# Delta-rule linear attention followed by a top-2 mixture-of-experts feed-forward layer

A Trainium2 kernel in raw Bass, and a series of changes to it. Each change is traced through the code, then its result is given.

The first phase runs attention over 16 steps and scatters each token's row into expert slots in `xs_d`. The second phase runs 16 units, one per batch and expert: the sync queue loads weights and slots into the buffer half of the unit's parity, the PE runs `hidden`, `flip` and `down`, ACT and DVE form the gated hidden values, and the Pool engine scatters the results into `y_d` by the row indices that `rows` computes. While the second batch's units run, the first batch's 8 tiles are loaded by `load_c`, combined and normalised on the DVE and stored by `store_c`; the second batch's tiles follow. Nothing is ordered automatically: every crossing between engines or DMA queues is a count on a semaphore, and in the second phase most waits are written as functions of the unit number n or the tile number c.

## The inputs

The reference program's inputs, by name, type and shape:

~~~text
L0_attn_x: float32 [2, 2048, 128]
L0_attn_Wq: float32 [128, 512]
L0_attn_Wk: float32 [128, 512]
L0_attn_Wv: float32 [128, 128]
L0_attn_Wb: float32 [128, 4]
L0_attn_Wg: float32 [128, 128]
L0_attn_Wo: float32 [128, 128]
L0_attn_norm_w: float32 [32]
L0_ffn_gate_w: float32 [8, 128]
L0_ffn_w1: float32 [8, 128, 448]
L0_ffn_w2: float32 [8, 448, 128]
L0_ffn_w3: float32 [8, 128, 448]
~~~

## The kernel

This version passes the check below. Parts that the changes do not touch are left out, as marked.

~~~python
from contextlib import ExitStack
import numpy as np
import concourse.bass as bass
from concourse import mybir
F32 = mybir.dt.float32
BF16 = mybir.dt.bfloat16
I32 = mybir.dt.int32
U32 = mybir.dt.uint32
ALU = mybir.AluOpType
ACT = mybir.ActivationFunctionType
AX = mybir.AxisListType
P = 128
B, S, D = 2, 2048, 128
H, DK, DV = 4, 128, 32
E, F, TOPK = 8, 448, 2
CAP = int(S * TOPK / E * 1.25)
FC, FW = 4, F // 4
NT = B * S // P
NP = NT // B
U = B * H
ROWS = B * E * CAP
SPARE = 4 * P
CT = CAP // P
HALF = CAP // 2
W = D + 1
RES = TOPK * S
NC = NT // 2
EPS = 1e-5
SCALE = DK ** -0.5
BLK = 16 * 32 + 16
VW = H * DV + H
ZEROS = 16 * (ROWS + B * RES) // P // 8
W_LOADS = 16 * (6 + H)
LOOP0, LOOP1 = 2, NP - 2
def wait(eng, sem, value):
    if isinstance(value, int) and value <= 0:
        return
    eng.wait_ge(sem, value)
def apart(eng):
    eng.nop(nofuse=True)
class Link:
    def __init__(self, eng, sem):
        self.eng, self.sem, self.n, self.off = eng, sem, 0, 0
    def __call__(self, ins):
        ins.then_inc(self.sem, 1)
        self.n += 1
        self.eng.wait_ge(self.sem, self.n + self.off)
    def enter(self, step, per_step):
        self.start, self.per, self.off = self.n, per_step, step * per_step
    def leave(self, steps):
        assert self.n - self.start == self.per, (self.n - self.start, self.per)
        self.n, self.off = self.start + self.per * steps, 0
def bc(ap, axis, n):
    shape = list(ap.shape)
    shape.insert(axis, n)
    return ap.unsqueeze(axis).to_broadcast(shape)
def build(nc, x, xT, Wq, Wk, Wvb, Wg, Wo, norm_w, gateT, w1, w2, w3, out):
    xs_d = nc.dram_tensor("slots_in", (ROWS + SPARE, W), F32, kind="Internal").ap()
    y_d = [nc.dram_tensor(f"results{b}", (RES + 2 * CAP, D), F32, kind="Internal").ap() for b in range(B)]
    x1_d = nc.dram_tensor("x1_store", (NT * P, D), F32, kind="Internal").ap()
    ad_d = nc.dram_tensor("a_diag", (U * 4, 2 * BLK), F32, kind="Internal").ap()
    xi_d = nc.dram_tensor("inv16", (2, U * P, 16), F32, kind="Internal").ap()
    def tile_of(rows, t):
        return rows.rearrange("(b t p) d -> p b t d", b=B, p=P)[:, :, bass.ds(t, 1), :].rearrange("p b o d -> p b (o d)")
    ctx = ExitStack()
    with ctx:
        def sb(name, shape, dt=F32):
            return ctx.enter_context(nc.sbuf_tensor(name, shape, dt))
        def sem(name):
            return ctx.enter_context(nc.semaphore(name))
        ps = ctx.enter_context(nc.psum_tensor("ps", [P, 8, 512], F32))
        ident = sb("ident", [P, P])
        strict = sb("strict", [P, P])
        upper = sb("upper", [P, P])
        tri = sb("tri", [P, P], BF16)
        ones = sb("ones", [P, P], BF16)
        iota8 = sb("iota8", [P, E])
        pidx = sb("pidx", [P, 1], I32)
        pbit = sb("pbit", [P, 1], I32)
        pcol = sb("pcol", [P, 1])
        low = sb("low", [P, 1])
        high = sb("high", [P, 1])
        spare = sb("spare", [P, 4])
        shift = sb("shift", [P, 4])
        id16 = sb("id16", [64, 16, 16])
        heads = sb("heads", [P, P])
        eps = sb("eps", [P, 1])
        one = sb("one", [P, 1])
        zeros = sb("zeros", [P, 8 * W])
        ids = sb("ids", [P, NP, B, TOPK])
        spare_y = sb("spare_y", [P, 2, CT])
        mask16 = sb("mask16", [P, P])
        mask32 = sb("mask32", [P, P])
        wq = sb("wq", [P, H * DK])
        wk = sb("wk", [P, H * DK])
        wvb = sb("wvb", [P, VW])
        wg = sb("wg", [P, H * DV])
        wo0 = sb("wo0", [P, D])
        wo = sb("wo", [P, D])
        nw = sb("nw", [P, 1])
        gt = sb("gt", [P, E])
        xTs = sb("xTs", [P, 2, 2 * P])
        xk = sb("xk", [P, 2, 2, D])
        KT = sb("KT", [P, 2, H, 2 * P])
        QT = sb("QT", [P, 2, H, 2 * P])
        K = sb("K", [P, 2, 2, H * DK])
        A = sb("A", [P, 2, U, P])
        PT = sb("PT", [P, 2, U, P])
        V = sb("V", [P, 2, H * DV])
        G = sb("G", [P, 2 * P])
        Vp = sb("Vp", [P, 2, U, DV])
        silu = sb("silu", [P, 2, 2 * P])
        c2 = sb("c2", [P, 2, U])
        ss = sb("ss", [P, U])
        ssp = sb("ssp", [P, U])
        rr = sb("rr", [P, U])
        lnk = sb("lnk", [P, U])
        rk = sb("rk", [P, U])
        br = sb("br", [P, U])
        eb = sb("eb", [P, 2, H])
        bden = sb("bden", [P, U])
        beta = sb("beta", [P, U])
        eg = sb("eg", [P, 2 * P])
        lsg = sb("lsg", [P, 2 * P])
        sg = sb("sg", [P, 2 * P])
        junk = sb("junk", [P, U, P])
        ab = sb("ab", [64, 16, 16])
# ... lines 128 to 139 left out
        TT = sb("TT", [P, U, P])
        St = sb("St", [P, U, DV])
        tmp = sb("tmp", [P, U, DV])
        R = sb("R", [P, U, DV])
# ... lines 144 to 166 left out
        M = sb("M", [P, 2, E], BF16)
# ... lines 168 to 182 left out
        w2s = sb("w2s", [FW, 2, FC, D])
        xe = sb("xe", [P, 2, CT, W])
        xeT = sb("xeT", [P, 2, CAP])
        hs = sb("hs", [FW, 2, HALF])
        hb = sb("hb", [FW, 2, FC, CAP])
        ye = sb("ye", [P, 2, CT, D])
        filled_s = sb("filled_s", [P, CT])
        row_m = sb("row_m", [P, CT])
        row_k = sb("row_k", [P, CT])
        row_f = sb("row_f", [P, CT])
        row = sb("row", [P, 2, CT], U32)
        yc = sb("yc", [P, 2, TOPK, 2, D])
        x1c = sb("x1c", [P, 2, 2, D])
# ... lines 196 to 259 left out
        row_ready = sem("row_ready")
        y_back = [sem("y_back0"), sem("y_back1")]
        yc_ld = [sem("yc_ld0"), sem("yc_ld1")]
        x1c_ld = [sem("x1c_ld0"), sem("x1c_ld1")]
# ... lines 264 to 267 left out
        block = ctx.enter_context(nc.Block())
        def phase_a(eng, step, link=None, per_body=0):
            step(-1, 1, True, False, False)
            step(0, 0, True, True, False)
            step(1, 1, True, True, True)
            with eng.Fori(0, (LOOP1 - LOOP0) // 2) as i:
                if link:
                    link.enter(i, per_body)
# ... lines 276 to 283 left out
        def _(sp):
# ... lines 285 to 288 left out
            def load_xT(r, par):
                wait(sp, filled, 12 * (r - 2) + 10)
                sp.dma_start(xTs[:, par, :].rearrange("d (b p) -> d b p", b=B),
                             xT.rearrange("d (b t p) -> d b t p", b=B, p=P)[:, :, bass.ds(r, 1), :]
                             .rearrange("d b o p -> d b (o p)")).then_inc(xT_ld[par], 16)
            blocks = ad_d.rearrange("b (k x) -> (b k) x", x=BLK)[:, 0:512].rearrange("b (r c) -> b r c", c=32)[:, :, 0:16]
            def step(p, par, s1, main, outq):
# ... lines 296 to 304 left out
                if isinstance(p, int) and p == 0:
                    for y in y_d:
                        for k in range(RES // P // 8):
                            sp.dma_start(y[k * 8 * P:(k + 1) * 8 * P, :].rearrange("(p r) d -> p (r d)", p=P),
                                         zeros[:, 0:8 * D]).then_inc(zero_st, 16)
# ... lines 310 to 331 left out
            phase_a(sp, step)
            xs_n = xs_d[0:ROWS, :].rearrange("(n p i) d -> n p i d", p=P, i=CT)
            def load_weights(n, e, par):
                wait(sp, h_mm, 8 * (n - 1))
                sp.dma_start(w1s[:, par, :], w1[bass.ds(e, 1)].rearrange("o p f -> p (o f)")).then_inc(ew_ld[par], 16)
                sp.dma_start(w3s[:, par, :], w3[bass.ds(e, 1)].rearrange("o p f -> p (o f)")).then_inc(ew_ld[par], 16)
                wait(sp, y_mm, n - 1)
                sp.dma_start(w2s[:, par], w2[bass.ds(e, 1)].rearrange("o (c p) d -> p (o c) d", p=FW)).then_inc(ew_ld[par], 16)
            def load_slots(n, par):
                wait(sp, xeT_mm, n - 1)
                wait(sp, row_ready, n - 1)
                sp.dma_start(xe[:, par], xs_n[bass.ds(n, 1)].rearrange("o p i d -> p (o i) d")).then_inc(xe_ld[par], 16)
            def load_unit(n, e, par):
                load_weights(n, e, par)
                load_slots(n, par)
            def load_c(b, i, par):
                c = b * (NC // B) + i
                wait(sp, cve_ready, c - 1)
                sp.dma_start(x1c[:, par], x1_d.rearrange("(t p) d -> p t d", p=P)
                             [:, bass.ds(2 * c, 2), :]).then_inc(x1c_ld[par], 16)
                for k in range(TOPK):
                    sp.dma_start(yc[:, par, k], y_d[b][k * S:(k + 1) * S, :].rearrange("(t p) d -> p t d", p=P)
                                 [:, bass.ds(2 * i, 2), :]).then_inc(yc_ld[par], 16)
            def store_c(c, par):
                sp.wait_ge(yo_ready, c + 1)
                sp.dma_start(out.rearrange("(t p) d -> p t d", p=P)[:, bass.ds(2 * c, 2), :],
                             yo[:, par]).then_inc(out_st[par], 16)
            load_weights(0, 0, 0)
            load_weights(1, 1, 1)
            sp.wait_ge(scat[0], 64 * (NP // 2))
            sp.wait_ge(scat[1], 64 * (NP // 2))
            sp.wait_ge(x1_st[0], 16 * (NP // 2))
            sp.wait_ge(x1_st[1], 16 * (NP // 2))
            load_slots(0, 0)
            load_slots(1, 1)
            with sp.Fori(0, E // 2 - 1) as i:
                for par in range(2):
                    load_unit(2 * i + par + 2, 2 * i + par + 2, par)
            load_unit(E, 0, 0)
            load_unit(E + 1, 1, 1)
            sp.wait_ge(y_back[0], 16 * CT * E // 2)
            sp.wait_ge(y_back[1], 16 * CT * E // 2)
            load_c(0, 0, 0)
            load_c(0, 1, 1)
            load_unit(E + 2, 2, 0)
            load_c(0, 2, 0)
            load_unit(E + 3, 3, 1)
            store_c(0, 0)
            with sp.Fori(1, E // 2 - 1) as i:
                for par in range(2):
                    load_c(0, 2 * i + par + 1, 1 - par)
                    load_unit(E + 2 * i + par + 2, 2 * i + par + 2, par)
                    store_c(2 * i + par - 1, 1 - par)
            load_c(0, E - 1, 1)
            store_c(E - 3, 1)
            store_c(E - 2, 0)
            sp.wait_ge(y_back[0], 16 * CT * E)
            sp.wait_ge(y_back[1], 16 * CT * E)
            load_c(1, 0, 0)
            load_c(1, 1, 1)
            store_c(E - 1, 1)
            with sp.Fori(0, E // 2 - 1) as i:
                for par in range(2):
                    load_c(1, 2 * i + par + 2, par)
                    store_c(E + 2 * i + par, par)
            for par in range(2):
                store_c(NC - 2 + par, par)
            for par in range(2):
                sp.wait_ge(out_st[par], 16 * NC // 2)
        @block.tensor
        def _(pe):
            mm = nc.tensor.matmul
            fill_bank = [g % 3 for g in range(12)]
            ZB, WB, CB, OB, MB = 3, 4, 5, 6, 7
            pe.wait_ge(w_ld, W_LOADS)
            pe.wait_ge(consts_pool, 5)
            def act_free(q, n):
                wait(pe, freed_act, 8 * q + n)
            def dve_free(q, n):
                wait(pe, freed_dve, 4 * q + n)
            def kt(q, par, g):
                if g == 0:
                    pe.wait_ge(xT_ld[par], 8 * q + 16 - 8 * par)
                    act_free(q - 1, 8)
                else:
                    dve_free(q - 1, 3)
                for k in range(2):
                    h = 2 * g + k
                    last = mm(ps[:, fill_bank[g], 256 * k:256 * k + 256], wk[:, DK * h:DK * h + DK], xTs[:, par, :],
                              start=True, stop=True)
                last.then_inc(filled, 1)
            def k_tok(q, par, j):
                if j == 0:
                    dve_free(q - 1, 4)
                else:
                    act_free(q, 1)
                mm(ps[:, fill_bank[2 + j], :], xTs[:, par, P * j:P * j + P], wk[:, :],
                   start=True, stop=True).then_inc(filled, 1)
            def vb(q, par):
                act_free(q, 2)
                for j in range(2):
                    last = mm(ps[:, fill_bank[4], VW * j:VW * j + VW], xTs[:, par, P * j:P * j + P], wvb[:],
                              start=True, stop=True)
                last.then_inc(filled, 1)
            def kk(q, par, j):
                act_free(q, 3 + j)
                for h in range(H):
                    kc = KT[:, par, h, P * j:P * j + P]
                    last = mm(ps[:, fill_bank[5 + j], P * h:P * h + P], kc, kc, start=True, stop=True)
                last.then_inc(filled, 1)
            def gate_t(q, par):
                act_free(q, 5)
                mm(ps[:, fill_bank[7], 0:2 * P], wg[:], xTs[:, par, :], start=True, stop=True).then_inc(filled, 1)
            def qt(q, par, g):
                dve_free(q, 1 + g)
                for k in range(2):
                    h = 2 * g + k
                    last = mm(ps[:, fill_bank[8 + g], 256 * k:256 * k + 256], wq[:, DK * h:DK * h + DK], xTs[:, par, :],
                              start=True, stop=True)
                last.then_inc(filled, 1)
            def kq(q, par, j):
                if j == 0:
                    act_free(q, 8)
                for h in range(H):
                    last = mm(ps[:, fill_bank[10 + j], P * h:P * h + P], KT[:, par, h, P * j:P * j + P],
                              QT[:, par, h, P * j:P * j + P], start=True, stop=True)
                last.then_inc(filled, 1)
# ... lines 459 to 515 left out
            def qs(p, par):
                wait(pe, o_ready, p)
                for u in range(U):
                    j, h = u // H, u % H
                    mm(ps[DV * h:DV * h + DV, OB, P * j:P * j + P], St[:, u, :], QT[:, par, h, P * j:P * j + P],
                       start=(j == 0), stop=False, skip_group_check=True)
            def t_r(p):
                pe.wait_ge(r_ready, p + 1)
                pe.wait_ge(lvl_act, 3 * p + 3)
                for u in range(U):
                    last = mm(ps[:, CB, 256 + DV * u:256 + DV * u + DV], TT[:, u, :], R[:, u, :], start=True, stop=True)
                last.then_inc(chain_mm, 1)
# ... lines 528 to 541 left out
            def o_sums(q):
                pe.wait_ge(osq_ready, q + 1)
                wait(pe, slot_ready, q)
                mm(ps[:, MB, 0:2 * P], heads[:], osq[:], start=True, stop=True).then_inc(out_mm, 1)
            def o_proj(q):
                pe.wait_ge(og_ready, q + 1)
                pe.wait_ge(wo_ready, 1)
                for j in range(2):
                    last = mm(ps[:, MB, P * j:P * j + P], og[:, P * j:P * j + P], wo[:], start=True, stop=True)
                last.then_inc(out_mm, 1)
            def x1_t(q, par):
                pe.wait_ge(x1_ready, q + 1)
                for j in range(2):
                    last = nc.tensor.transpose(ps[:, MB, P * j:P * j + P], x1[:, par, j, 0, 0:D], ident[:])
                last.then_inc(out_mm, 1)
            def logits(q):
                pe.wait_ge(x1T_ready, q + 1)
                for j in range(2):
                    last = mm(ps[:, MB, E * j:E * j + E], x1T[:, P * j:P * j + P], gt[:], start=True, stop=True)
                last.then_inc(out_mm, 1)
# ... lines 562 to 623 left out
            def flip(n, par):
                pe.wait_ge(xe_ld[par], 8 * n + 16 - 8 * par)
                wait(pe, xeT_ready, 2 * n)
                for i in range(CT):
                    last = nc.tensor.transpose(ps[:, i // 4, P * (i % 4):P * (i % 4) + P], xe[:, par, i, 0:D], ident[:])
                last.then_inc(xeT_mm, 1)
            def hidden(n, par):
# ... lines 631 to 641 left out
            def down(n, par):
                pe.wait_ge(h_ready, 8 * n + 8)
                wait(pe, ye_ready, n)
                for i in range(CT):
                    for c in range(FC):
                        last = mm(ps[:, 6 + i // 4, P * (i % 4):P * (i % 4) + P], hb[:, par, c, P * i:P * i + P],
                                  w2s[:, par, c, :], start=(c == 0), stop=(c == FC - 1))
                last.then_inc(y_mm, 1)
            pe.wait_ge(slot_ready, NP)
            def unit(n, par):
                hidden(n, par)
                flip(n + 1, 1 - par)
                down(n, par)
            flip(0, 0)
            for par in range(2):
                unit(par, par)
            with pe.Fori(1, B * E // 2 - 1) as i:
                for par in range(2):
                    unit(2 * i + par, par)
# ... lines 661 to 666 left out
        def _(act):
# ... lines 668 to 671 left out
            ZB, WB, CB, OB, MB = 3, 4, 5, 6, 7
            def rsqrt(out_ap, ln_ap, in_ap):
                link(af(ln_ap, in_ap, ACT.Ln))
                return af(out_ap, ln_ap, ACT.Exp, scale=-0.5)
# ... lines 676 to 685 left out
            def vb_out(q):
                act.wait_ge(filled, 12 * q + 5)
                wait(act, gate_ready, 2 * q)
                both = ps[:, fill_bank[4], 0:2 * VW].rearrange("p (j c) -> p j c", j=2)
                af(eb[:], both[:, :, H * DV:], ACT.Exp, scale=-1.0)
                af(V[:], both[:, :, 0:H * DV], ACT.Copy).then_inc(freed_act, 1)
# ... lines 692 to 699 left out
            def q_out(q, par, g):
                act.wait_ge(filled, 12 * q + 9 + g)
                af(QT[:, par, 2 * g:2 * g + 2, :], ps[:, fill_bank[8 + g], :].rearrange("p (h t) -> p h t", h=2),
                   ACT.Copy, scale=SCALE).then_inc(freed_act, 1)
            def delta(p):
                act.wait_ge(chain_mm, 4 * p + 2)
                af(dl[:].rearrange("p u d -> p (u d)"), ps[:, CB, 256:512], ACT.Copy).then_inc(d_ready, 1)
            def o_out(p, par):
                act.wait_ge(chain_mm, 4 * p + 4)
                wait(act, og_ready, p)
                af(o[:], ps[:, OB, 0:2 * P], ACT.Copy).then_inc(o_ready, 1)
            def kt_out(q, par, g):
                act.wait_ge(filled, 12 * q + g + 1)
                if g == 0:
                    wait(act, chain_mm, 4 * (q - 2) + 1)
                af(KT[:, par, 2 * g:2 * g + 2, :], ps[:, fill_bank[g], :].rearrange("p (h t) -> p h t", h=2),
                   ACT.Copy).then_inc(freed_act, 1)
            def k_norm(q):
                act.wait_ge(ssp_ready, q + 1)
                rsqrt(rk[:], lnk[:], ssp[:]).then_inc(rk_ready, 1)
            def o_norm(p):
                act.wait_ge(out_mm, 5 * p + 1)
                link(af(oln[:], ps[:, MB, 0:2 * P], ACT.Ln, scale=1.0 / DV, bias=eps[:]))
                af(orms[:], oln[:], ACT.Exp, scale=-0.5).then_inc(orms_ready, 1)
# ... lines 724 to 741 left out
            def z128_out(p):
                act.wait_ge(lvl_mm, 6 * p + 5)
                af(z128[:], ps[0:64, ZB, :].rearrange("p (u c) -> p u c", u=U), ACT.Copy).then_inc(lvl_act, 1)
            def t_out(p):
                act.wait_ge(lvl_mm, 6 * p + 6)
                af(TT[0:64, :, 64:128], ps[0:64, WB, :].rearrange("p (u c) -> p u c", u=U), ACT.Copy,
                   scale=-1.0).then_inc(lvl_act, 1)
            def x1_rstd(p):
                act.wait_ge(ve_ready, p + 1)
                rsqrt(rstd[:], vl[:], ve[:]).then_inc(rstd_ready, 1)
            def x1T_out(p):
                act.wait_ge(out_mm, 5 * p + 3)
                af(x1T[:], ps[:, MB, 0:256], ACT.Copy).then_inc(x1T_ready, 1)
            def softmax(p):
                act.wait_ge(nm_ready, p + 1)
                for j in range(2):
                    last = af(e8[:, j, :], v8[:, j, :], ACT.Exp, bias=nm[:, j:j + 1], accum_out=es[:, j:j + 1])
                last.then_inc(e8_ready, 1)
# ... lines 760 to 795 left out
            def turn(n, par):
                act.wait_ge(xeT_mm, n + 1)
                wait(act, h_mm, 8 * (n - 1))
                af(xeT[:, par, 0:512], ps[:, 0, :], ACT.Copy).then_inc(xeT_ready, 1)
                af(xeT[:, par, 512:CAP], ps[:, 1, 0:CAP - 512], ACT.Copy).then_inc(xeT_ready, 1)
            def gate(n, s):
                act.wait_ge(h_mm, 8 * n + s + 1)
                wait(act, h_ready, 8 * n + s - 1)
                af(hs[:, s % 2, :], ps[0:FW, 2 + s % 2, 0:HALF], ACT.Silu).then_inc(hs_ready, 1)
            def y_out(n, par):
                act.wait_ge(y_mm, n + 1)
                wait(act, y_back[par], CT * (8 * n - 8 * par))
                af(ye[:, par, 0:4, :], ps[:, 6, :].rearrange("p (i d) -> p i d", i=4), ACT.Copy)
                af(ye[:, par, 4, :], ps[:, 7, 0:P], ACT.Copy).then_inc(ye_ready, 1)
# ... lines 810 to 817 left out
            y_out(1, 1)
            with act.Fori(1, B * E // 2 - 1) as i:
                for par in range(2):
                    n = 2 * i + par
                    for s in range(8):
                        gate(n, s)
                    turn(n + 1, 1 - par)
                    y_out(n, par)
            for s in range(8):
                gate(B * E - 2, s)
            turn(B * E - 1, 1)
            y_out(B * E - 2, 0)
            for s in range(8):
                gate(B * E - 1, s)
            y_out(B * E - 1, 1)
        @block.vector
        def _(dve):
            link = Link(dve, link_dve)
            v = nc.vector
            fill_bank = [g % 3 for g in range(12)]
            ZB, WB, CB, OB, MB = 3, 4, 5, 6, 7
            for t in (TT, x64, xh, z64, St, carry):
                v.memset(t[:], 0.0)
            v.memset(eps[:], EPS)
            v.memset(one[:], 1.0)
            v.memset(minus_half[:], -0.5)
            dve.wait_ge(consts_pool, 6)
            link(v.tensor_scalar(pbit[:], pidx[:], 16, None, ALU.bitwise_and))
            link(v.tensor_copy(pcol[:], pbit[:]))
            link(v.tensor_scalar(high[:], pcol[:], 1.0 / 16, None, ALU.mult))
            link(v.tensor_scalar(low[:], high[:], -1.0, 1.0, ALU.mult, ALU.add))
            link(v.tensor_copy(pcol[:], pidx[:]))
            for k in range(4):
                link(v.tensor_scalar(spare[:, k:k + 1], pcol[:], float(ROWS + P * k), None, ALU.add))
                link(v.tensor_scalar(shift[:, k:k + 1], spare[:, k:k + 1], -1.0, float(k // TOPK * E * CAP - 1),
                                     ALU.mult, ALU.add))
            for k in range(2 * CT):
                v.tensor_scalar(spare_y[:, k // CT, k % CT:k % CT + 1], pcol[:], float(RES + P * k), None, ALU.add)
            v.tensor_copy(tri[:], upper[:])
            link(v.memset(ones[:], 1.0))
            v.tensor_copy(M[:, 0, :], tri[:, 0:E]).then_inc(consts_dve, 1)
            dve.wait_ge(w_ld, W_LOADS)
            v.tensor_scalar(wo[:], wo0[:], nw[:], None, ALU.mult).then_inc(wo_ready, 1)
            def spread(p):
                dve.wait_ge(xi_ld, 16 * p + 16)
                v.tensor_tensor(x16d[:].rearrange("p u (b c) -> p u b c", c=16), bc(xi[:, 0], 2, 8),
                                bc(mask16[:].rearrange("p (b c) -> p b c", c=16), 1, U), ALU.mult)
                v.tensor_scalar(x32T[:, :, 0:16], xi[:, 1], low[:], None, ALU.mult).then_inc(prep, 1)
            def factors(q, par):
                dve.wait_ge(freed_act, 8 * q + 4)
                v.tensor_scalar(ssp[:], ss[:], 1e-12, None, ALU.add).then_inc(ssp_ready, 1)
                dve.wait_ge(ssp_ready, q + 1)
                v.reciprocal(rr[:], ssp[:])
                dve.wait_ge(freed_act, 8 * q + 5)
                link(v.tensor_scalar(bden[:], eb[:].rearrange("p j h -> p (j h)"), 1.0, None, ALU.add))
                link(v.reciprocal(beta[:], bden[:]))
                v.tensor_tensor(c2[:, par, :], beta[:], rr[:], ALU.mult)
                dve.wait_ge(rk_ready, q + 1)
                v.tensor_tensor(br[:], beta[:], rk[:], ALU.mult).then_inc(br_ready, 1)
                dve.wait_ge(br_ready, q + 1)
            def z32_out(p):
                dve.wait_ge(lvl_mm, 6 * p + 1)
                v.tensor_copy(z32[:], ps[:, ZB, 0:128].rearrange("p (u c) -> p u c", u=U)).then_inc(lvl_dve, 1)
            def x32_out(p):
                dve.wait_ge(lvl_mm, 6 * p + 2)
                link(v.scalar_tensor_tensor(out=x32T[:, :, 16:32], in0=xi[:, 1], scalar=high[:],
                                            in1=ps[:, WB, 0:128].rearrange("p (u c) -> p u c", u=U),
                                            op0=ALU.mult, op1=ALU.subtract))
                v.transpose(x32[:].rearrange("p u c -> p (u c)"),
                            x32T[:].rearrange("p u c -> p (u c)")).then_inc(lvl_dve, 1)
            def z64_out(p):
                dve.wait_ge(lvl_mm, 6 * p + 3)
                for m in range(2):
                    s = slice(64 * m, 64 * m + 32)
                    last = v.tensor_copy(z64[s], ps[s, ZB, 0:256].rearrange("p (u c) -> p u c", u=U))
                last.then_inc(lvl_dve, 1)
            def t64_out(p):
                dve.wait_ge(lvl_mm, 6 * p + 4)
                dve.wait_ge(lvl_act, 3 * p + 1)
                for m in (1, 0):
                    s = slice(64 * m, 64 * m + 32)
                    last = v.tensor_scalar(TT[s, :, 64 * m + 32:64 * m + 64],
                                           ps[s, WB, 0:256].rearrange("p (u c) -> p u c", u=U), -1.0, None, ALU.mult)
                link(last)
                for u in range(U):
                    last = v.transpose(x64[32:64, u, 0:32], TT[0:32, u, 32:64])
                last.then_inc(lvl_dve, 1)
            def residual(p, par):
                dve.wait_ge(out_mm, 5 * p + 2)
                dve.wait_ge(xk_ld[par], 8 * p + 16 - 8 * par)
                v.tensor_tensor(r1[:], ps[:, MB, 0:256].rearrange("p (j d) -> p j d", j=2), xk[:, par],
                                ALU.add).then_inc(r1_ready, 1)
                dve.wait_ge(r1_ready, p + 1)
                moments(r1).then_inc(ve_ready, 1)
# ... lines 912 to 947 left out
            def moments(src):
# ... lines 949 to 954 left out
                link(last)
                return v.tensor_scalar(ve[:], mv[:, :, 1], EPS, None, ALU.add)
            def lower(q, par, j):
                dve.wait_ge(filled, 12 * q + 6 + j)
# ... lines 959 to 973 left out
            def chain_r(p, par):
                dve.wait_ge(chain_mm, 4 * p + 1)
                link(v.tensor_tensor(tmp[:], ps[:, CB, 0:256].rearrange("p (u d) -> p u d", u=U),
                                     bc(c2[:, par, :], 2, DV), ALU.mult))
                dve.wait_ge(gate_ready, 2 * p + 2)
                v.tensor_tensor(R[:], Vp[:, par], tmp[:], ALU.subtract).then_inc(r_ready, 1)
            def chain_s(p):
                dve.wait_ge(chain_mm, 4 * p + 3)
                v.tensor_tensor(St[:], St[:], ps[:, CB, 0:256].rearrange("p (u d) -> p u d", u=U),
                                ALU.add).then_inc(s_ready, 1)
            def route(q):
                dve.wait_ge(out_mm, 5 * q + 4)
# ... lines 986 to 991 left out
                for j in range(2):
                    last = v.max_index(i8[:, j, :], v8[:, j, :], lg[:, j, :])
                v.tensor_scalar(nm[:], v8[:, :, 0], -1.0, None, ALU.mult).then_inc(nm_ready, 1)
                dve.wait_ge(nm_ready, q + 1)
                link(v.tensor_copy(idxf[:], i8[:, :, 0:TOPK]))
                link(v.tensor_tensor(oh[:].rearrange("p j k e -> p (j k) e"), bc(iota8[:], 1, 4),
                                     bc(idxf[:].rearrange("p j k -> p (j k)"), 2, E), ALU.is_equal))
                v.tensor_tensor(M[:], oh[:, :, 0, :], oh[:, :, 1, :], ALU.add).then_inc(M_ready, 1)
            def place(q, par):
                dve.wait_ge(out_mm, 5 * q + 5)
                link(v.tensor_tensor(cc[:], ps[:, MB, 0:B * E].rearrange("p (j e) -> p j e", j=B), carry[:], ALU.add))
                v.tensor_tensor(carry[:], ps[:, MB, B * E:2 * B * E].rearrange("p (j e) -> p j e", j=B), carry[:], ALU.add)
                for j in range(2):
                    last = v.tensor_tensor(pr[:, j], oh[:, j], bc(cc[:, j, :], 1, TOPK), ALU.mult)
                link(last)
                link(v.tensor_reduce(cnt[:], pr[:].rearrange("p j k e -> p (j k) e"), AX.X, ALU.add))
                v.tensor_scalar(valid[:], cnt[:], float(CAP), None, ALU.is_le)
                link(v.scalar_tensor_tensor(out=sl[:], in0=idxf[:].rearrange("p j k -> p (j k)"), scalar=float(CAP),
                                            in1=cnt[:], op0=ALU.mult, op1=ALU.add))
                link(v.tensor_tensor(sd[:], sl[:], shift[:], ALU.add))
                link(v.tensor_tensor(sv[:], sd[:], valid[:], ALU.mult))
                link(v.tensor_tensor(slf[:], sv[:], spare[:], ALU.add))
                wait(dve, scat[par], 4 * (8 * q - 8 * par))
                v.tensor_copy(slot[:, par, :], slf[:])
                dve.wait_ge(e8_ready, q + 1)
                link(v.reciprocal(rs[:], es[:]))
                link(v.tensor_tensor(wv[:], e8[:, :, 0:TOPK], bc(rs[:], 2, TOPK), ALU.mult))
                v.tensor_tensor(gates[:, bass.ds(4 * q, 4)], wv[:].rearrange("p j k -> p (j k)"), valid[:],
                                ALU.mult).then_inc(slot_ready, 1)
            phase_a(dve, step, link, DVE_LINKS)
            def gated(n, par, s):
                dve.wait_ge(hs_ready, 8 * n + s + 1)
                if s == 0:
                    wait(dve, y_mm, n - 1)
                c, g = s // 2, s % 2
                v.tensor_tensor(hb[:, par, c, HALF * g:HALF * g + HALF], ps[0:FW, 4 + g, 0:HALF], hs[:, g, :],
                                ALU.mult).then_inc(h_ready, 1)
            def rows(n, par):
                dve.wait_ge(xe_ld[par], 8 * n + 16 - 8 * par)
                v.tensor_scalar(filled_s[:], xe[:, par, :, D], 0.0, None, ALU.is_gt)
                link(v.scalar_tensor_tensor(out=row_m[:], in0=xe[:, par, :, D], scalar=-1.0, in1=spare_y[:, par],
                                            op0=ALU.add, op1=ALU.subtract))
                link(v.tensor_tensor(row_k[:], row_m[:], filled_s[:], ALU.mult))
                link(v.tensor_tensor(row_f[:], row_k[:], spare_y[:, par], ALU.add))
                wait(dve, y_back[par], CT * (8 * n - 8 * par))
                v.tensor_copy(row[:, par, :], row_f[:]).then_inc(row_ready, 1)
            def unit(n, par):
                rows(n, par)
                for s in range(8):
                    gated(n, par, s)
            def combine(b, i, par):
                c = b * (NC // B) + i
                dve.wait_ge(yc_ld[par], 2 * (8 * c + 16 - 8 * par))
                dve.wait_ge(x1c_ld[par], 8 * c + 16 - 8 * par)
                for j in range(2):
                    last = v.scalar_tensor_tensor(out=ya[:, j, :], in0=yc[:, par, 0, j, :],
                                                  scalar=gates[:, bass.ds(8 * i + 4 * j + 2 * b, 1)],
                                                  in1=x1c[:, par, j, :], op0=ALU.mult, op1=ALU.add)
                link(last)
                for j in range(2):
                    last = v.scalar_tensor_tensor(out=yb[:, j, :], in0=yc[:, par, 1, j, :],
                                                  scalar=gates[:, bass.ds(8 * i + 4 * j + 2 * b + 1, 1)],
                                                  in1=ya[:, j, :], op0=ALU.mult, op1=ALU.add)
                link(last)
                moments(yb).then_inc(cve_ready, 1)
            def normed(c, par):
                dve.wait_ge(crstd_ready, c + 1)
                wait(dve, out_st[par], 8 * c - 8 * par)
                for j in range(2):
                    last = v.tensor_scalar(yo[:, par, j, :], yb[:, j, :], mv[:, j, 0:1], rstd_c[:, j:j + 1],
                                           ALU.subtract, ALU.mult)
                last.then_inc(yo_ready, 1)
            unit(0, 0)
            unit(1, 1)
            with dve.Fori(1, E // 2) as i:
                link.enter(i - 1, 6)
                for par in range(2):
                    unit(2 * i + par, par)
            link.leave(E // 2 - 1)
            unit(E, 0)
# ... lines 1072 to 1074 left out
            combine(0, 1, 1)
            with dve.Fori(1, E // 2) as i:
                link.enter(i - 1, 14)
                for par in range(2):
# ... lines 1079 to 1085 left out
            combine(1, 1, 1)
            with dve.Fori(1, E // 2) as i:
                link.enter(i - 1, 8)
                for par in range(2):
# ... lines 1090 to 1094 left out
        def _(pool):
            link = Link(pool, link_pool)
            g = nc.gpsimd
            g.memset(zeros[:], 0.0).then_inc(consts_pool, 1)
# ... lines 1099 to 1132 left out
            def solve(q):
                wait(pool, xi_st, 16 * q)
                apart(pool)
                link(g.tensor_copy(xs[:, 0], id16[:]))
                pool.wait_ge(ab_ld, 16 * q + 16)
                for j in range(15):
                    n = 15 - j
                    pr_ = prod[:, 0:n * (j + 1)].rearrange("p (i c) -> p i c", c=j + 1)
                    link(g.tensor_tensor(pr_, bc(ab[:, j + 1:, j], 2, j + 1), bc(xs[:, 0, j, 0:j + 1], 1, n), ALU.mult))
                    link(g.tensor_tensor(xs[:, 0, j + 1:, 0:j + 1], xs[:, 0, j + 1:, 0:j + 1], pr_, ALU.subtract))
                apart(pool)
                g.tensor_copy(xs[:, 1], xs[:, 0].rearrange("p r c -> p c r")).then_inc(solved, 1)
            def squares(p):
                pool.wait_ge(o_ready, p + 1)
                g.tensor_tensor(osq[:], o[:], o[:], ALU.mult).then_inc(osq_ready, 1)
            def gated_out(p, par):
                pool.wait_ge(orms_ready, p + 1)
                link(g.tensor_tensor(on[:], o[:], orms[:], ALU.mult))
                wait(pool, out_mm, 5 * (p - 1) + 2)
                g.tensor_tensor(og[:], on[:], silu[:, par], ALU.mult).then_inc(og_ready, 1)
            def joins(q, par):
                pool.wait_ge(freed_dve, 4 * q + 2)
                wait(pool, lvl_mm, 6 * (q - 1) + 1)
                g.tensor_tensor(m32[:], A[:, par], bc(mask32[:], 1, U), ALU.mult).then_inc(m32_ready, 1)
            def scatter(p, par):
                pool.wait_ge(slot_ready, p + 1)
                if isinstance(p, int) and p == 0:
                    pool.wait_ge(zero_st, ZEROS)
                apart(pool)
                for j in range(2):
                    for k in range(TOPK):
                        at = slot[:, par, 2 * j + k:2 * j + k + 1]
                        g.indirect_dma_start(out=xs_d[:, :], out_offset=bass.IndirectOffsetOnAxis(ap=at, axis=0),
                                             in_=x1[:, par, j, k, :], in_offset=None).then_inc(scat[par], 16)
            def silu_v(q, par):
                pool.wait_ge(sg_ready, q + 1)
                g.tensor_tensor(silu[:, par], G[:], sg[:], ALU.mult).then_inc(gate_ready, 1)
                pool.wait_ge(br_ready, q + 1)
                wait(pool, r_ready, q - 1)
                g.tensor_tensor(Vp[:, par], V[:].rearrange("p j (h d) -> p (j h) d", h=H), bc(br[:], 2, DV),
                                ALU.mult).then_inc(gate_ready, 1)
            def step(p, par, s1, main, outq):
                q, npar, o_ = p + 1, 1 - par, p - 1
                if outq:
                    squares(o_)
                    gated_out(o_, npar)
                if s1:
                    joins(q, npar)
                    solve(q)
                if outq:
                    scatter(o_, npar)
                if s1:
                    silu_v(q, npar)
            phase_a(pool, step, link, POOL_LINKS)
            def send_back(b, n, par):
                pool.wait_ge(row_ready, n + 1)
                pool.wait_ge(ye_ready, n + 1)
                wait(pool, y_back[par], CT * (8 * n - 8 * par))
                apart(pool)
                for i in range(CT):
                    g.indirect_dma_start(out=y_d[b][:, :], in_=ye[:, par, i, :], in_offset=None,
                                         out_offset=bass.IndirectOffsetOnAxis(ap=row[:, par, i:i + 1], axis=0)
                                         ).then_inc(y_back[par], 16)
            def c_rstd(c):
                pool.wait_ge(cve_ready, c + 1)
                g.tensor_tensor(rstd_c[:], ve[:], minus_half[:], ALU.pow).then_inc(crstd_ready, 1)
            send_back(0, 0, 0)
            send_back(0, 1, 1)
            with pool.Fori(1, E // 2) as i:
                for par in range(2):
                    send_back(0, 2 * i + par, par)
            with pool.Fori(0, E // 2) as i:
                for par in range(2):
                    send_back(1, E + 2 * i + par, par)
                    c_rstd(2 * i + par)
            with pool.Fori(0, E // 2) as i:
                for par in range(2):
                    c_rstd(E + 2 * i + par)
ACT_LINKS = 8
DVE_LINKS = 40
POOL_LINKS = 64
def kernel(L0_attn_x, L0_attn_Wq, L0_attn_Wk, L0_attn_Wv, L0_attn_Wb, L0_attn_Wg, L0_attn_Wo, L0_attn_norm_w,
           L0_ffn_gate_w, L0_ffn_w1, L0_ffn_w2, L0_ffn_w3):
    import concourse.bacc as bacc
    from concourse.bass_utils import run_bass_kernel_spmd
    x = np.ascontiguousarray(L0_attn_x).reshape(B * S, D)
    arrays = {
        "x": x, "xT": np.ascontiguousarray(x.T),
        "Wq": np.ascontiguousarray(L0_attn_Wq), "Wk": np.ascontiguousarray(L0_attn_Wk),
        "Wvb": np.ascontiguousarray(np.concatenate([np.asarray(L0_attn_Wv), np.asarray(L0_attn_Wb)], axis=1)),
        "Wg": np.ascontiguousarray(L0_attn_Wg),
        "Wo": np.ascontiguousarray(L0_attn_Wo),
        "norm_w": np.ascontiguousarray(L0_attn_norm_w),
        "gateT": np.ascontiguousarray(np.asarray(L0_ffn_gate_w).T),
        "w1": np.ascontiguousarray(L0_ffn_w1), "w2": np.ascontiguousarray(L0_ffn_w2),
        "w3": np.ascontiguousarray(L0_ffn_w3),
    }
    nc = bacc.Bacc("TRN2", target_bir_lowering=False, num_devices=1)
    args = [nc.dram_tensor(n, a.shape, F32, kind="ExternalInput").ap() for n, a in arrays.items()]
    out = nc.dram_tensor("result", (B * S, D), F32, kind="ExternalOutput").ap()
    build(nc, *args, out)
    r = run_bass_kernel_spmd(nc, [arrays], core_ids=[0])
    return r.results[0]["result"].reshape(B, S, D)
~~~

## The check

Each version is built for the chip and then run in the instruction-level simulator with its race detector on. The run must end, and the outputs must be finite and agree with the reference within bounds. A version can fail by a data race (a PSUM bank conflict among them), a semaphore race, a deadlock, NaN or inf, wrong values, a read of memory that it has not written, or a refusal by the build. The simulator fills memory that was never written with NaN and refuses most reads of bytes that still belong to an earlier tile.

## Change 1, to the kernel above

~~~diff
--- before.py
+++ after.py
@@ -369,13 +369,12 @@
                     load_unit(2 * i + par + 2, 2 * i + par + 2, par)
             load_unit(E, 0, 0)
             load_unit(E + 1, 1, 1)
+            load_unit(E + 2, 2, 0)
             sp.wait_ge(y_back[0], 16 * CT * E // 2)
             sp.wait_ge(y_back[1], 16 * CT * E // 2)
             load_c(0, 0, 0)
+            load_unit(E + 3, 3, 1)
             load_c(0, 1, 1)
-            load_unit(E + 2, 2, 0)
-            load_c(0, 2, 0)
-            load_unit(E + 3, 3, 1)
             store_c(0, 0)
             with sp.Fori(1, E // 2 - 1) as i:
                 for par in range(2):
~~~

The change issues `load_unit(E + 2, 2, 0)` before the `y_back` waits and `load_unit(E + 3, 3, 1)` between the first two `load_c` calls, and removes `load_c(0, 2, 0)`. Two things are to be checked: whether the waits inside the moved `load_unit` calls can be met without a later sync-queue transfer, and whether every `combine` gets its load and its counts of `yc_ld` and `x1c_ld`.

`load_unit(E + 2, 2, 0)` asks for `h_mm` >= 72 and for `y_mm`, `xeT_mm` and `row_ready` >= 9, all raised by units up to 8. The PE's `unit` puts `flip(9, 1)` ahead of `down(8, 0)`. `load_unit(E + 3, 3, 1)` asks for 80 and 10, and `flip(10, 0)` stands ahead of `down(9, 1)`. Units 8, 9 and 10 are all requested earlier on the sync queue, so these waits lean on no slot or weight load issued later.

For tile 2, `combine` has c = 2 and par = 0 and waits for `yc_ld[0]` >= 2 * 32 = 64. `load_c(0, 0, 0)` supplies two transfers of 16, which is 32. The loop's `load_c(0, 2 * i + par + 1, 1 - par)` begins with tile 3 in slot 1 and goes on to tile 4 in slot 0. No call loads tile 2.

`load_c(0, 4, 0)` waits for `cve_ready` >= 3 before it transfers anything. Combines 0 and 1 have raised it to 2, and the third increment belongs to tile 2's combine. The DVE waits for `yc_ld[0]`, which only the sync queue raises, and the sync queue waits for that combine.

Verdict: it deadlocks.

Result: the version deadlocked.

~~~text
DeadlockException: Deadlock detected!
simulate(): machine quiescent with 14 timeline(s) still parked — deadlock:
  Core 0: DVE waits for SP, SP waits for DVE.
  The program has branches, so an instruction said to be still to come may never run.
  Core 0: DVE is stuck at I-4383 (EventSemaphore, just before kernel.py:1046): yc_ld0 (Sem168) is 32 and must be >= 64. SP I-440 (DMACopy, kernel.py:353) would add 16, but comes 2 instructions after I-5751, where SP is stuck; 5 more instructions would add to it.
  Core 0: SP is stuck at I-5751 (FusedRegOps, just before kernel.py:350): cve_ready (Sem172) is 2 and must be >= 3. DVE I-4427 (TensorScalarPtr, kernel.py:955) would add 1, but comes 18 instructions after I-4383, where DVE is stuck; 5 more instructions would add to it.
[cut]
~~~

## Change 2, to the kernel above

~~~diff
--- before.py
+++ after.py
@@ -369,22 +369,21 @@
                     load_unit(2 * i + par + 2, 2 * i + par + 2, par)
             load_unit(E, 0, 0)
             load_unit(E + 1, 1, 1)
+            load_unit(E + 2, 2, 0)
             sp.wait_ge(y_back[0], 16 * CT * E // 2)
             sp.wait_ge(y_back[1], 16 * CT * E // 2)
             load_c(0, 0, 0)
+            load_unit(E + 3, 3, 1)
             load_c(0, 1, 1)
-            load_unit(E + 2, 2, 0)
-            load_c(0, 2, 0)
-            load_unit(E + 3, 3, 1)
             store_c(0, 0)
             with sp.Fori(1, E // 2 - 1) as i:
                 for par in range(2):
-                    load_c(0, 2 * i + par + 1, 1 - par)
                     load_unit(E + 2 * i + par + 2, 2 * i + par + 2, par)
+                    load_c(0, 2 * i + par, par)
                     store_c(2 * i + par - 1, 1 - par)
-            load_c(0, E - 1, 1)
-            store_c(E - 3, 1)
-            store_c(E - 2, 0)
+            for par in range(2):
+                load_c(0, E - 2 + par, par)
+                store_c(E - 3 + par, 1 - par)
             sp.wait_ge(y_back[0], 16 * CT * E)
             sp.wait_ge(y_back[1], 16 * CT * E)
             load_c(1, 0, 0)
@@ -1187,7 +1186,6 @@
             def send_back(b, n, par):
                 pool.wait_ge(row_ready, n + 1)
                 pool.wait_ge(ye_ready, n + 1)
-                wait(pool, y_back[par], CT * (8 * n - 8 * par))
                 apart(pool)
                 for i in range(CT):
                     g.indirect_dma_start(out=y_d[b][:, :], in_=ye[:, par, i, :], in_offset=None,
~~~

The change reorders the sync queue's second-batch unit loads against `load_c` and `store_c`, loading combine tiles 2 to 7 one step later, and removes the `y_back[par]` wait from `send_back`. Two things are to be checked: whether the new order loads every unit and tile once without a cycle of waits, and whether same-parity scatters into `y_d` stay ordered through `ye_ready` and `row_ready`.

`load_unit` covers units 8 to 11, then 12 to 15 in the loop. `load_c(0, ...)` covers tiles 0 and 1, then 2 to 5, then 6 and 7; `store_c` covers 0, 1 to 4, 5, 6 and the kept 7. Unit m + 10 waits for `y_mm` >= m + 9, so for `down` of unit m + 8; the flip ahead of that reads unit m + 9, already requested. The DVE's peeled steps run from `unit(E, 0)` to `combine(0, 1, 1)`: a step opens with its unit and closes with its combine. Unit m + 8 thus stands behind combine m - 1, whose tile was issued earlier. `load_c` of tile m waits for `cve_ready` >= m - 1, the slot's previous combine. `store_c` of m - 1 needs that combine and, through `c_rstd`, unit m + 7; `normed` of m - 1 also waits through `out_st` for store m - 3, issued before unit m + 9. No wait points forward.

`send_back` waits for `row_ready` and `ye_ready` >= n + 1. Before raising these, `rows` and `y_out` wait for `y_back[par]` to reach 80 per earlier unit of that parity, which is five scatters of 16 each. Same-parity scatters stay ordered.

Verdict: it passes the check.

Result: the version passed the check.

## Change 3, on top of change 2

~~~diff
--- before.py
+++ after.py
@@ -56,7 +56,7 @@
     return ap.unsqueeze(axis).to_broadcast(shape)
 def build(nc, x, xT, Wq, Wk, Wvb, Wg, Wo, norm_w, gateT, w1, w2, w3, out):
     xs_d = nc.dram_tensor("slots_in", (ROWS + SPARE, W), F32, kind="Internal").ap()
-    y_d = [nc.dram_tensor(f"results{b}", (RES + 2 * CAP, D), F32, kind="Internal").ap() for b in range(B)]
+    y_d = [nc.dram_tensor(f"results{b}", (RES + CAP, D), F32, kind="Internal").ap() for b in range(B)]
     x1_d = nc.dram_tensor("x1_store", (NT * P, D), F32, kind="Internal").ap()
     ad_d = nc.dram_tensor("a_diag", (U * 4, 2 * BLK), F32, kind="Internal").ap()
     xi_d = nc.dram_tensor("inv16", (2, U * P, 16), F32, kind="Internal").ap()
@@ -88,7 +88,7 @@
         one = sb("one", [P, 1])
         zeros = sb("zeros", [P, 8 * W])
         ids = sb("ids", [P, NP, B, TOPK])
-        spare_y = sb("spare_y", [P, 2, CT])
+        spare_y = sb("spare_y", [P, CT])
         mask16 = sb("mask16", [P, P])
         mask32 = sb("mask32", [P, P])
         wq = sb("wq", [P, H * DK])
@@ -850,8 +850,8 @@
                 link(v.tensor_scalar(spare[:, k:k + 1], pcol[:], float(ROWS + P * k), None, ALU.add))
                 link(v.tensor_scalar(shift[:, k:k + 1], spare[:, k:k + 1], -1.0, float(k // TOPK * E * CAP - 1),
                                      ALU.mult, ALU.add))
-            for k in range(2 * CT):
-                v.tensor_scalar(spare_y[:, k // CT, k % CT:k % CT + 1], pcol[:], float(RES + P * k), None, ALU.add)
+            for k in range(CT):
+                v.tensor_scalar(spare_y[:, k:k + 1], pcol[:], float(RES + P * k), None, ALU.add)
             v.tensor_copy(tri[:], upper[:])
             link(v.memset(ones[:], 1.0))
             v.tensor_copy(M[:, 0, :], tri[:, 0:E]).then_inc(consts_dve, 1)
@@ -1028,10 +1028,10 @@
             def rows(n, par):
                 dve.wait_ge(xe_ld[par], 8 * n + 16 - 8 * par)
                 v.tensor_scalar(filled_s[:], xe[:, par, :, D], 0.0, None, ALU.is_gt)
-                link(v.scalar_tensor_tensor(out=row_m[:], in0=xe[:, par, :, D], scalar=-1.0, in1=spare_y[:, par],
+                link(v.scalar_tensor_tensor(out=row_m[:], in0=xe[:, par, :, D], scalar=-1.0, in1=spare_y[:],
                                             op0=ALU.add, op1=ALU.subtract))
                 link(v.tensor_tensor(row_k[:], row_m[:], filled_s[:], ALU.mult))
-                link(v.tensor_tensor(row_f[:], row_k[:], spare_y[:, par], ALU.add))
+                link(v.tensor_tensor(row_f[:], row_k[:], spare_y[:], ALU.add))
                 wait(dve, y_back[par], CT * (8 * n - 8 * par))
                 v.tensor_copy(row[:, par, :], row_f[:]).then_inc(row_ready, 1)
             def unit(n, par):
@@ -1194,9 +1194,7 @@
             def c_rstd(c):
                 pool.wait_ge(cve_ready, c + 1)
                 g.tensor_tensor(rstd_c[:], ve[:], minus_half[:], ALU.pow).then_inc(crstd_ready, 1)
-            send_back(0, 0, 0)
-            send_back(0, 1, 1)
-            with pool.Fori(1, E // 2) as i:
+            with pool.Fori(0, E // 2) as i:
                 for par in range(2):
                     send_back(0, 2 * i + par, par)
             with pool.Fori(0, E // 2) as i:
~~~

The change shrinks `spare_y` to one set of `CT` columns used by both parities, cuts each `y_d` to `RES + CAP` rows, and folds the first two `send_back` calls into their loop. Two things are to be checked: whether every row index computed in `rows` lies inside the smaller `y_d`, and whether scatters of consecutive units that address the same spare rows are ordered.

An empty slot has `filled_s` = 0, so its `row_f` is the `spare_y` entry. The largest entry is 4096 + 4 * 128 + 127 = 4735, and `y_d` now has 4096 + 640 = 4736 rows. Filled slots keep their own index, which the diff leaves alone. The spare indices fit.

`place` fills an expert's slots upward from 0, and `xs_n` puts slot 5p + i at partition p, column i, so empty slots are the highest. Experts average 512 tokens; any two with at most 635 both leave p = 127, i = 0 empty and both address row 4096 + 127 = 4223. Unit 0's first scatter raises `y_back[0]` from 0 to 16. Unit 1's `send_back` waits only for `row_ready` and `ye_ready` >= 2, and of the two `y_back` counts `rows(1, 1)` and `y_out(1, 1)` look only at `y_back[1]`, with value 0. No line holds unit 1 for `y_back[0]`, and by the Trainium skill's page "DMA: Bandwidth & Descriptors" the shared queue does not order the two writes.

They race on `results0`. `load_c` reads only rows below `RES`, so a chip's output would not be harmed; the check still refuses the pair.

Verdict: it fails with a data race.

Result: the version failed with a data race.

~~~text
RaceCondition: Single-core race (core 0)
WRITE(results0) without proper synchronization with prior op WRITE(results0) that updates y_back0 to 16, but this WRITE only waited on y_back0 >= 0. Both are SDMA packets (numbered per (queue, engine) ring, over the whole run, in the order their producers registered them): prior is packet #64 on SWDGE queue 0 (qPoolDynamic) engine 10; current is packet #69 on SWDGE queue 0 (qPoolDynamic) engine 10: same ring (engine 10), but no packet from #64 up to (not including) #69 carries DMB or WB, and a bit on the later packet itself orders nothing before it. Remedy: DMB or WB on the earlier packet (or  [cut]
[cut]
~~~

## Change 4, on top of change 2

~~~diff
--- before.py
+++ after.py
@@ -1186,6 +1186,7 @@
             def send_back(b, n, par):
                 pool.wait_ge(row_ready, n + 1)
                 pool.wait_ge(ye_ready, n + 1)
+                wait(pool, y_back[par], CT * (8 * n - 8 * par))
                 apart(pool)
                 for i in range(CT):
                     g.indirect_dma_start(out=y_d[b][:, :], in_=ye[:, par, i, :], in_offset=None,
@@ -1194,9 +1195,7 @@
             def c_rstd(c):
                 pool.wait_ge(cve_ready, c + 1)
                 g.tensor_tensor(rstd_c[:], ve[:], minus_half[:], ALU.pow).then_inc(crstd_ready, 1)
-            send_back(0, 0, 0)
-            send_back(0, 1, 1)
-            with pool.Fori(1, E // 2) as i:
+            with pool.Fori(0, E // 2) as i:
                 for par in range(2):
                     send_back(0, 2 * i + par, par)
             with pool.Fori(0, E // 2) as i:
~~~

The change puts the `y_back[par]` wait back into `send_back` and folds the two peeled `send_back` calls into a loop that starts at zero. Two things are to be checked: whether the wait, now built from the loop variable, is accepted and satisfied in the first iteration, and whether in each later iteration its value equals the count that earlier same-parity scatters add to `y_back[par]`.

In the loop n = 2 * i + par, so the wait's value is CT * (8 * n - 8 * par) = 5 * 16 * i = 80 * i for both parities. It is an expression of the loop variable and not an `int`, so `wait` skips its early return and calls `eng.wait_ge`, the form that `row_ready` and `ye_ready` already take with n + 1. In the first iteration the value is 0, and a count that starts at 0 and only rises meets it. `Fori(0, E // 2)` has i = 0 to 3, so the units are 0 to 7, once each and in order.

One `send_back` issues CT = 5 scatters of 16, so it adds 80 to `y_back[par]`. Ahead of iteration i, exactly i units of that parity have been issued, giving 80 * i, the awaited value; reaching it takes every one of those increments. In the second loop n = E + 2 * i + par gives 320 + 80 * i, which is four batch-0 units plus i. `rows` and `y_out` wait for the same count before they raise `row_ready` and `ye_ready`, so the restored wait holds nothing up.

Verdict: it passes the check.

Result: the version passed the check.

## Change 5, to the kernel above

~~~diff
--- before.py
+++ after.py
@@ -1187,7 +1187,6 @@
             def send_back(b, n, par):
                 pool.wait_ge(row_ready, n + 1)
                 pool.wait_ge(ye_ready, n + 1)
-                wait(pool, y_back[par], CT * (8 * n - 8 * par))
                 apart(pool)
                 for i in range(CT):
                     g.indirect_dma_start(out=y_d[b][:, :], in_=ye[:, par, i, :], in_offset=None,
~~~

The change removes from `send_back` the wait on `y_back[par]` that preceded each unit's indirect writes to `y_d`. Two things are to be checked: whether the `y_back[par]` waits in `y_out` and `rows` order a unit's scatters after those of the previous unit of its parity, and whether each awaited `y_back` count still implies that all the scatters it stands for have landed.

`y_out(n, par)` on ACT executes `wait(act, y_back[par], CT * (8 * n - 8 * par))` before either copy into `ye[:, par]`, and its second copy raises `ye_ready`. `rows(n, par)` on the DVE has the same wait ahead of the `v.tensor_copy` that writes `row[:, par, :]` and raises `row_ready`. Both engines take the units in order, so `ye_ready` >= n + 1 in `send_back` implies that unit n's wait has passed. For n = 2, par = 0 that wait is 80; for n = 3, par = 1 it is also 80. The scatters of unit n therefore follow those of unit n - 2.

Each unit adds five scatters of 16 to its parity's semaphore, so 80. Unit n's own scatters start only after `y_out(n, par)` has passed, so the count cannot exceed the awaited 80 * (n // 2) before then, and the Trainium skill's page "DMA: Bandwidth & Descriptors" says the full increment means all data has landed. The sync queue's 16 * CT * E // 2 = 320 is four units per parity, and unit 8 or 9 adds nothing until 320 is reached. Its 640 is all eight.

Verdict: it passes the check.

Result: the version passed the check.
